# A change to a kernel

A Trainium2 kernel in Tile. Each change is traced through the code before it is run; then its result is given, and at the end why.

## The inputs

From the reference program:

~~~python
kernel_name = 'mk_gnn_preln_d2_gnn_r8_57db95'
~~~

The reference program's inputs, by name, type and shape:

~~~text
x: float32 [12500, 64]
src: int32 [200000]
dst: int32 [200000]
edge_attr_2: float32 [200000, 2]
edge_attr_64: float32 [200000, 64]
L0_gnn_u: float32 [1, 64]
L0_gnn_W1: float32 [128, 128]
L0_gnn_b1: float32 [128]
L0_gnn_W2: float32 [128, 64]
L0_gnn_b2: float32 [64]
L1_gnn_W_fc: float32 [64, 64]
L1_gnn_W_attn: float32 [1, 386]
L1_gnn_W_edge: float32 [2, 2]
L1_gnn_W_e2n: float32 [64, 2]
L1_gnn_W_m1: float32 [64, 64]
L1_gnn_W_m2: float32 [64, 64]
~~~

## The kernel

This version passes the check below. Parts that the changes do not touch are left out, as marked.

~~~python
from contextlib import ExitStack
import numpy as np
import concourse.bass as bass
import concourse.tile as tile
from concourse import mybir
from concourse._compat import with_exitstack
from concourse.masks import make_identity
F32 = mybir.dt.float32
F16 = mybir.dt.float16
BF16 = mybir.dt.bfloat16
I32 = mybir.dt.int32
AF = mybir.ActivationFunctionType
ALU = mybir.AluOpType
AX = mybir.AxisListType
PSUM = bass.MemoryType.PSUM
DRAM = bass.MemoryType.DRAM
P = 128
N = 12500
E = 200000
D = 64
H = 98
NP = P * H
T = 1563
EP = P * T
NTAB = NP + P
KT = 4
G4 = 4
C0 = 4
NEG = -1.0e38
MAGIC = 12582912.0
EPS = 1e-5
WN = 5
WG = 16
SG = WN * WG
R = 96
GB = R // WG
WB = 4
NBLK = 7
H1 = -(-(N - NBLK * R * WN) // P)
H2 = H - H1
N0 = P * H1
WC = WN * H
C1 = 32
ECAP = E * N0 // N + 1250
TA = -(-ECAP // P)
EPA = P * TA
GR = 8
ELOW = (E * N0 // N - 1250) // GR * GR
NR = (E - ELOW) // GR + 1
PADW = P + GR
W0 = 261
R1 = 68
WSC = 1024.0
def bc(ap, shape):
    return ap.to_broadcast(list(shape))
@with_exitstack
def gnn_kernel(ctx, tc, x, src, dstx, ea2, ea64, W1, b1, W2, b2, WfcT, wattn, Wedge, We2nT, Wm1, Wm2, pw, out,
               dbg=None):
    nc = tc.nc
    V, S, PE, PL, SY = nc.vector, nc.scalar, nc.tensor, nc.gpsimd, nc.sync
    cp = ctx.enter_context(tc.tile_pool(name="const", bufs=1))
    dr = ctx.enter_context(tc.tile_pool(name="dram", bufs=1, space=DRAM))
    def nodes(t):
        return (t[:N0, :].rearrange("(p h) f -> p h f", p=P), t[N0:NP, :].rearrange("(p h) f -> p h f", p=P))
    def part(views, c0, c1):
        return views[0][:, c0:c1, :] if c1 <= H1 else views[1][:, c0 - H1 : c1 - H1, :]
    tabs = [dr.tile([NTAB, 65], F32, name=f"tab{k}") for k in range(KT)]
    ztab = dr.tile([NTAB, 66], F32, name="ztab")
    etab = dr.tile([NTAB, 1], F32, name="etab")
    dE = dr.tile([EP + NP, 1], F32, name="dE")
    states = dr.tile([EPA + P, R1], F32, name="states")
    srcw = dr.tile([NR, P], I32, name="srcw")
    ea2w = dr.tile([NR, 2 * P], F32, name="ea2w")
    recd = dr.tile([NBLK * R, 4 * P], F32, name="recd")
    opd = dr.tile([NBLK * R // WB, P, WB * P], BF16, name="opd")
    ptd = dr.tile([NBLK * R // WB, P, WB * P], BF16, name="ptd")
    numt = dr.tile([NTAB, 65], F32, name="numt")
    attt = dr.tile([NTAB, 2], F32, name="attt")
    fst = dr.tile([NTAB, R1], F32, name="fst")
    tabv = [nodes(t) for t in tabs]
    zv, ev_ = nodes(ztab), nodes(etab)
    zs = cp.tile([P, H, 66], F32, name="zs")
    hT = cp.tile([P, NBLK, R], BF16, name="hT")
    cT = cp.tile([P, NBLK, R], F16, name="cT")
    cnt = cp.tile([P, H], F32, name="cnt")
    deg = cp.tile([P, H, 2], F32, name="deg")
    dsc = cp.tile([P, H1], I32, name="dsc")
    fin = cp.tile([P, H1], I32, name="fin")
    has = cp.tile([P, H1], F32, name="has")
    xn = cp.tile([P, H, D], F32, name="xn")
    NC0 = -(-T // W0)
    bad = cp.tile([P, NC0 + 1 + 2 * NBLK], F32, name="bad")
    badi = cp.tile([1, 1], I32, name="badi")
    V.memset(bad, 0.0)
    mid = ExitStack()
    mp = mid.enter_context(tc.tile_pool(name="mid", bufs=1))
    xbt = mp.tile([D, H, P], F32, name="xbt")
    l0 = ExitStack()
    l0.enter_context(tc.manual_schedule(engines={mybir.EngineType.SP}))
    lp = l0.enter_context(tc.tile_pool(name="l0", bufs=1))
    srci = lp.tile([P, T], I32, name="srci")
    sv0 = src[:EP].rearrange("(p t) -> p t", p=P)
    T0 = 64
    SY.dma_start(srci[:, :T0], sv0[:, :T0])
    pwt = cp.tile([P, 2], F32, name="pwt")
    SY.dma_start(pwt, pw)
    zero = zs.rearrange("p h f -> p (h f)")
    NZ = NTAB * 65 // P
    V.memset(zero, 0.0)
    def clear(k, pieces=4):
        tv = tabs[k].rearrange("(p h) f -> p (h f)", p=P)
        for c in range(pieces):
            a, b = NZ * c // pieces, NZ * (c + 1) // pieces
            SY.dma_start(tv[:, a:b], zero[:, a:b])
    NX = 12
    xbufs = [lp.tile([P, C0, 66], F32, name=f"xb{i}") for i in range(NX)]
    ea = ea64.rearrange("p (t f) -> p t f", f=D)
    def load(c):
        if c * C0 < T:
            w = min(C0, T - c * C0)
            SY.dma_start(xbufs[c % NX][:, :w, :D], ea[:, c * C0 : c * C0 + w, :])
    load(0)
    clear(0)
    load(1)
    load(2)
    clear(1)
    SY.dma_start(srci[:, T0:], sv0[:, T0:])
    for c in range(3, 6):
        load(c)
    clear(2)
    for c in range(6, 9):
        load(c)
    clear(3)
    for c in range(9, NX - 1):
        load(c)
    tab_of = [0] * 6 + [0, 1] * 6 + [0, 1, 2] * 6
    tab_of += [t % KT for t in range(T - len(tab_of))]
    ident = cp.tile([P, P], F32, name="ident")
    make_identity(nc, ident)
    tp = cp.tile([P, 1], F32, name="tp")
    PL.iota(tp, pattern=[[0, 1]], base=0, channel_multiplier=1, allow_small_or_imprecise_dtypes=True)
    io = cp.tile([P, P], F32, name="io")
    PL.iota(io, pattern=[[1, P]], base=0, channel_multiplier=0, allow_small_or_imprecise_dtypes=True)
    io490 = cp.tile([P, WC], F16, name="io490")
    PL.iota(io490, pattern=[[1, WC]], base=0, channel_multiplier=0, allow_small_or_imprecise_dtypes=True)
    for t in xbufs:
        V.memset(t[:, :, 64:65], 1.0)
        V.tensor_copy(t[:, :, 65:66], bc(pwt[:, None, 0:1], [P, C0, 1]))
    srcf = lp.tile([P, T], F32, name="srcf")
    V.tensor_copy(srcf[:, :T0], srci[:, :T0])
    trash = cp.tile([P, 1], F32, name="trash")
    V.tensor_scalar(trash, tp, float(NP), None, op0=ALU.add)
    iob = cp.tile([P, P], BF16, name="iob")
    V.tensor_copy(iob, io)
    idb = cp.tile([P, P], BF16, name="idb")
    V.tensor_copy(idb, ident)
    eps = cp.tile([P, 1], F32, name="eps")
    V.memset(eps, EPS)
    b2b = cp.tile([P, D], F32, name="b2b")
    w1s = cp.tile([P, P], F32, name="w1s")
    b1s = cp.tile([P, 1], F32, name="b1s")
    w2s = cp.tile([P, D], F32, name="w2s")
    wz = cp.tile([P, 67], F32, name="wz")
    vb = cp.tile([P, 2], F32, name="vb")
    mb = cp.tile([P, 2, D], F32, name="mb")
    mv = cp.tile([2, 2, D], F32, name="mv")
    w2c = cp.tile([P, D], F32, name="w2c")
    b2c = cp.tile([P, D], F32, name="b2c")
    def weights(wp_, ps0):
        SY.dma_start(b2b, bc(b2[None, :], [P, D]))
        SY.dma_start(w1s, W1)
        SY.dma_start(b1s, b1[:, None])
        SY.dma_start(w2s, W2)
        V.memset(wz, 0.0)
        V.memset(wz[D:, 66:67], 1.0 / D)
        SY.dma_start(wz[:D, :D], WfcT)
        blks = wp_.tile([D, 6], F32, name="blks")
        SY.dma_start(blks, wattn[0, : 6 * D].rearrange("(k f) -> f k", f=D))
        we = wp_.tile([2, 1], F32, name="we")
        SY.dma_start(we, wattn[0, 6 * D :][:, None])
        wed = wp_.tile([2, 2], F32, name="wed")
        SY.dma_start(wed, Wedge)
        we2 = wp_.tile([2, D], F32, name="we2")
        SY.dma_start(we2, We2nT)
        wm = wp_.tile([D, 2, D], F32, name="wm")
        SY.dma_start(wm[:, 0, :], Wm1)
        SY.dma_start(wm[:, 1, :], Wm2)
        yield 0.0
        yield 3.0
        red = wp_.tile([P, 2], F32, name="red")
        V.tensor_reduce(red[:, 0:1], w2s, axis=AX.X, op=ALU.add)
        V.tensor_scalar(red[:, 0:1], red[:, 0:1], 1.0 / D, None, op0=ALU.mult)
        V.tensor_scalar(w2c, w2s, red[:, 0:1], None, op0=ALU.subtract)
        V.tensor_reduce(red[:, 1:2], b2b, axis=AX.X, op=ALU.add)
        V.tensor_scalar(red[:, 1:2], red[:, 1:2], 1.0 / D, None, op0=ALU.mult)
        V.tensor_scalar(b2c, b2b, red[:, 1:2], None, op0=ALU.subtract)
        yield 1.0
        pt = ps0.tile([P, 512], F32, name="ptx")
        PE.transpose(pt[:D, :D], wz[:D, :D], ident[:D, :D])
        wfn = wp_.tile([D, D], F32, name="wfn")
        V.tensor_copy(wfn, pt[:D, :D])
        yield 3.0
        pq = ps0.tile([P, 512], F32, name="ptx")
        PE.matmul(pq[:D, 0:1], wfn, blks[:, 0:1], start=True, stop=True)
        PE.matmul(pq[:D, 1:2], wfn, blks[:, 3:4], start=True, stop=True)
        V.tensor_copy(wz[:D, D : D + 2], pq[:D, 0:2])
        yield 3.0
        pr = ps0.tile([P, 512], F32, name="ptx")
        PE.matmul(pr[:, 0:2], bc(we, [2, P]), wed, start=True, stop=True)
        PE.matmul(pr[:, 64:128], bc(wed[:, 0:1], [2, P]), we2, start=True, stop=True)
        PE.matmul(pr[:, 128:192], bc(wed[:, 1:2], [2, P]), we2, start=True, stop=True)
        V.tensor_copy(vb, pr[:, 0:2])
        V.tensor_copy(mb.rearrange("p a b -> p (a b)"), pr[:, 64:192])
        yield 3.0
        pw_ = ps0.tile([P, 512], F32, name="ptx")
        for k in range(2):
            PE.matmul(pw_[:2, k * D : (k + 1) * D], blks[:, k + 1 :: 3], wm[:, k, :], start=True, stop=True)
        V.tensor_copy(mv.rearrange("p a b -> p (a b)"), pw_[:2, : 2 * D])
        yield 3.0
    dpf = lp.tile([P, T], BF16, name="dpf")
    dhf = lp.tile([P, T], BF16, name="dhf")
    wp = l0.enter_context(tc.tile_pool(name="l0w", bufs=3))
    wq = l0.enter_context(tc.tile_pool(name="win", bufs=1))
    psr = l0.enter_context(tc.tile_pool(name="psr", bufs=2, space=PSUM))
    psy = l0.enter_context(tc.tile_pool(name="psy", bufs=2, space=PSUM))
    psh = l0.enter_context(tc.tile_pool(name="psh", bufs=1, space=PSUM))
    psx = l0.enter_context(tc.tile_pool(name="psx", bufs=3, space=PSUM))
    def place(pp, hh, v, tmp):
        m, b = tmp
        V.tensor_scalar(m, v, float(N0), None, op0=ALU.is_ge)
        V.tensor_scalar(b, v, 1.0 / H2, (0.5 - N0) / H2 - 0.5, op0=ALU.mult, op1=ALU.add)
        V.tensor_scalar(b, b, MAGIC, MAGIC, op0=ALU.add, op1=ALU.subtract)
        V.tensor_scalar(hh, v, 1.0 / H1, 0.5 / H1 - 0.5, op0=ALU.mult, op1=ALU.add)
        V.tensor_scalar(hh, hh, MAGIC, MAGIC, op0=ALU.add, op1=ALU.subtract)
        V.tensor_tensor(b, b, hh, op=ALU.subtract)
        V.tensor_tensor(b, b, m, op=ALU.mult)
        V.tensor_tensor(pp, b, hh, op=ALU.add)
        V.scalar_tensor_tensor(v, hh, -float(H1), v, op0=ALU.mult, op1=ALU.add)
        V.tensor_scalar(hh, hh, float(H1 - H2), float(H1 - N0), op0=ALU.mult, op1=ALU.add)
        V.tensor_tensor(hh, hh, m, op=ALU.mult)
        V.tensor_tensor(v, v, hh, op=ALU.add)
        V.scalar_tensor_tensor(v, b, -float(H2), v, op0=ALU.mult, op1=ALU.add)
    hist = psh.tile([P, 512], F32, name="hist")
    def side():
        yield from weights(wq, psx)
        SY.dma_start(xn[:, :H1, :], x[:N0, :].rearrange("(p h) f -> p h f", p=P))
        SY.dma_start(xn[:, H1:, :], x[N0:, :].rearrange("(p h) f -> p h f", p=P))
        for c in range(0, T, W0):
            w = min(W0, T - c)
            di = wq.tile([P, W0 + 1], I32, name="di0")
            a = dstx[c : c + 1]
            SY.dma_start(di[:, : w + 1], bass.AP(tensor=a.tensor, offset=a.offset, ap=[[T, P], [1, w + 1]]))
            vx = wq.tile([P, W0 + 1], F32, name="plx")
            v = vx[:, 1:]
            m, b, hh, pp = (wq.tile([P, W0], F32, name=f"pl{i}") for i in range(4))
            if c == 0:
                V.tensor_copy(srcf[:, T0:], srci[:, T0:])
# ... lines 258 to 261 left out
            V.tensor_copy(dpf[:, c : c + w], pp[:, :w])
            V.tensor_copy(dhf[:, c : c + w], v[:, :w])
            yield 5.0
        for t in range(T):
            op = wp.tile([P, P], BF16, name="op")
            V.tensor_scalar(op, iob, dpf[:, t : t + 1], None, op0=ALU.is_equal)
            oh = wp.tile([P, H], BF16, name="oh")
            V.tensor_scalar(oh, iob[:, :H], dhf[:, t : t + 1], None, op0=ALU.is_equal)
            PE.matmul(hist[:, :H], op, oh, start=(t == 0), stop=(t == T - 1))
            yield 0.32
        V.tensor_copy(cnt, hist[:, :H])
        tot = wq.tile([P, 4], F32, name="tot")
        V.tensor_reduce(tot[:, 0:1], cnt[:, :H1], axis=AX.X, op=ALU.add)
        V.tensor_reduce(tot[:, 1:2], cnt[:, H1:], axis=AX.X, op=ALU.add)
        tri = wq.tile([P, 2, P], F32, name="tri")
# ... lines 277 to 279 left out
        pb = psx.tile([P, 512], F32, name="ptx")
# ... lines 281 to 284 left out
        ends = wq.tile([P, H], F32, name="ends")
        ones = wq.tile([P, H], F32, name="ones")
# ... lines 287 to 291 left out
        el = wq.tile([P, 1], F32, name="el")
        V.memset(el, float(E))
        S.dma_start(etab[NP:, :], el)
        f = wq.tile([P, H1], F32, name="f")
        V.tensor_scalar(f, ends[:, :H1], -1.0, 0.0, op0=ALU.add, op1=ALU.max)
        V.tensor_scalar(fin, f, float(EPA - 1), None, op0=ALU.min)
        none = wq.tile([P, H1], F32, name="none")
        PL.iota(none, pattern=[[1, H1]], base=EP, channel_multiplier=H1, allow_small_or_imprecise_dtypes=True)
        V.tensor_tensor(f, ends[:, :H1], cnt[:, :H1], op=ALU.subtract)
        V.tensor_tensor(f, f, none, op=ALU.subtract)
        V.tensor_scalar(has, cnt[:, :H1], 0.0, None, op0=ALU.is_gt)
        V.tensor_tensor(f, f, has, op=ALU.mult)
        V.tensor_tensor(dsc, f, none, op=ALU.add)
        V.tensor_copy(deg[:, :, 1], cnt)
        V.tensor_scalar(bad[:, NC0 : NC0 + 1], ends[:, H1 - 1 : H1], float(EPA), None, op0=ALU.is_gt)
        yield 4.0
        for b in range(NBLK):
            n0 = N0 + b * R * WN
            en = wq.tile([R, 6], F32, name="en", bufs=2)
            S.dma_start(en[:, 0:1], etab[n0 - 1 : n0 - 1 + R * WN, :].rearrange("(r w) o -> r (w o)", w=WN)[:, 0:1])
            S.dma_start(en[:, 1:], etab[n0 : n0 + R * WN, :].rearrange("(r w) o -> r (w o)", w=WN))
            wr = wq.tile([R, 2], F32, name="wr", bufs=2)
# ... lines 314 to 320 left out
            ri = wq.tile([R, 1], I32, name="ri", bufs=2)
            V.tensor_scalar(ri, wr[:, 0:1], float(NR - 1), None, op0=ALU.min)
            sw = wq.tile([R, P], I32, name="sw")
            PL.indirect_dma_start(out=sw, out_offset=None, in_=srcw, in_offset=bass.IndirectOffsetOnAxis(ap=ri, axis=0))
            ew = wq.tile([R, 2 * P], F32, name="ew")
            PL.indirect_dma_start(out=ew, out_offset=None, in_=ea2w, in_offset=bass.IndirectOffsetOnAxis(ap=ri, axis=0))
            yield 1.0
            rec = wq.tile([R, 4, P], F32, name="rec")
            dl = rec[:, 0, :]
# ... lines 330 to 336 left out
            S.dma_start(recd[b * R : (b + 1) * R, :], rec.rearrange("r a e -> r (a e)"))
            yield 2.0
            pl = [wq.tile([R, P], F32, name=f"w{i}") for i in range(5)]
            V.tensor_copy(pl[0], sw)
# ... lines 341 to 346 left out
            px = psx.tile([P, 512], F32, name="ptx")
            for i, a in enumerate((2, 0, 3)):
                PE.transpose(px[:, i * R : (i + 1) * R], pl[a], ident[:R, :R])
            pT = wq.tile([P, R], F32, name="pT", bufs=2)
            S.copy(pT, px[:, :R])
            S.copy(hT[:, b, :], px[:, R : 2 * R])
            S.copy(cT[:, b, :], px[:, 2 * R : 3 * R])
            yield 4.0
            for i0 in range(0, R, WB):
                os = wq.tile([P, WB, P], BF16, name="os", bufs=3)
                ps = wq.tile([P, WB, P], BF16, name="ps", bufs=3)
                for i in range(WB):
                    V.tensor_scalar(os[:, i, :], iob, pT[:, i0 + i : i0 + i + 1], None, op0=ALU.is_equal)
                px = psx.tile([P, 512], F32, name="ptx")
                for i in range(WB):
                    PE.matmul(px[:, i * P : (i + 1) * P], os[:, i, :], idb, start=True, stop=True)
                S.copy(ps.rearrange("p a b -> p (a b)"), px[:, : WB * P])
                k = (b * R + i0) // WB
                S.dma_start(opd[k], os.rearrange("p a b -> p (a b)"))
                S.dma_start(ptd[k], ps.rearrange("p a b -> p (a b)"))
                yield 0.65
        bm = wq.tile([P, 2], F32, name="bm")
        V.tensor_reduce(bm[:, 0:1], bad, axis=AX.X, op=ALU.max)
        px = psx.tile([P, 512], F32, name="ptx")
        PE.transpose(px[:1, :P], bm[:, 0:1], ident)
        V.tensor_reduce(bm[:1, 1:2], px[:1, :P], axis=AX.X, op=ALU.max)
        V.tensor_scalar(badi, bm[:1, 1:2], 0.0, None, op0=ALU.is_gt)
    LNW = 7
    def norm():
        for c0 in range(0, H, LNW):
            w = LNW
            xs = xn[:, c0 : c0 + w, :]
            mn = wp.tile([P, w], F32, name="ln_m", bufs=2)
            V.tensor_reduce(mn, xs, axis=AX.X, op=ALU.add)
            V.tensor_scalar(mn, mn, 1.0 / D, None, op0=ALU.mult)
            xc = wp.tile([P, w, D], F32, name="ln_c", bufs=2)
            V.tensor_tensor(xc, xs, bc(mn[:, :, None], [P, w, D]), op=ALU.subtract)
            sq = wp.tile([P, w, D], F32, name="ln_s", bufs=2)
            S.activation(sq, xc, AF.Square)
            yield 1.5
            vr = wp.tile([P, w], F32, name="ln_v", bufs=2)
            V.tensor_reduce(vr, sq, axis=AX.X, op=ALU.add)
            S.activation(vr, vr, AF.Sqrt, bias=eps, scale=1.0 / D)
            V.reciprocal(vr, vr)
            S.activation(sq, xc, AF.Relu)
            V.tensor_tensor(zs[:, c0 : c0 + w, :D], sq, bc(vr[:, :, None], [P, w, D]), op=ALU.mult)
            V.tensor_tensor(xc, xc, bc(b2c[:, None, :], [P, w, D]), op=ALU.add)
            yield 2.0
            for j in range(0, w, 4):
                k = min(4, w - j)
                pt = psx.tile([P, 512], F32, name="ptx")
                for i in range(k):
                    PE.transpose(pt[:D, i * P : (i + 1) * P], xc[:, j + i, :], ident)
                S.copy(xbt[:, c0 + j : c0 + j + k, :].rearrange("p h n -> p (h n)"), pt[:D, : k * P])
    def spread():
        z1 = wq.tile([P, 256], F32, name="z1")
        V.memset(z1, 0.0)
        SY.dma_start(ztab[NP:, :], z1[:, :66])
        SY.dma_start(states[EPA:, :], z1[:, :R1])
        left = NP - N0 - NBLK * R * WN
        if left > 0:
            SY.dma_start(numt[NP - left : NP, :], z1[:left, :65])
            SY.dma_start(attt[NP - left : NP, :], z1[:left, :2])
        dv = dE[:EPA, :].rearrange("(p t) o -> p (t o)", p=P)
        for c in range(0, TA, 256):
            w = min(256, TA - c)
            SY.dma_start(dv[:, c : c + w], z1[:, :w])
        yield
        step = 512
        for r in range(0, NR, step):
            n = min(step, NR - r)
            a = src[ELOW + GR * r : ELOW + GR * r + 1]
            SY.dma_start(srcw[r : r + n, :], bass.AP(tensor=a.tensor, offset=a.offset, ap=[[GR, n], [1, P]]))
            a = ea2[2 * (ELOW + GR * r) : 2 * (ELOW + GR * r) + 1]
            yield
            SY.dma_start(ea2w[r : r + n, :], bass.AP(tensor=a.tensor, offset=a.offset, ap=[[2 * GR, n], [1, 2 * P]]))
            yield
    groups = [(t, min(G4, T - t)) for t in range(0, T, G4)]
    NGR = len(groups)
    sides = side()
    norms = norm()
    spr = spread()
    kept = {}
    def g_rows(g):
        t0, w = groups[g]
        pr = psr.tile([P, G4, P], F32, name="pr")
        for i in range(w):
            PE.transpose(pr[:, i, :], bc(srcf[:, t0 + i : t0 + i + 1], [P, P]), ident)
        kept[g, "r"] = pr
    def g_same(g):
        t0, w = groups[g]
        pr = kept.pop((g, "r"))
        same = wp.tile([P, G4, P], F32, name="same")
        V.tensor_tensor(same[:, :w], pr[:, :w], bc(srcf[:, t0 : t0 + w, None], [P, w, P]), op=ALU.is_equal)
        kept[g, "s"] = same
    def g_sum(g):
        t0, w = groups[g]
        same = kept.pop((g, "s"))
        xb = xbufs[(t0 // C0) % NX]
        py = psy.tile([P, G4, 66], F32, name="py")
        for i in range(w):
            PE.matmul(py[:, i, :], same[:, i, :], xb[:, (t0 + i) % C0, :], start=True, stop=True)
        y = wp.tile([P, G4, 66], F32, name="y", bufs=5)
        S.copy(y[:, :w].rearrange("p a b -> p (a b)"), py[:, :w].rearrange("p a b -> p (a b)"))
        kept[g, "y"] = y
    def g_add(g):
        t0, w = groups[g]
        y = kept.pop((g, "y"))
        ix = wp.tile([P, G4], F32, name="ix", bufs=4)
        V.tensor_scalar(ix[:, :w], y[:, :w, 65], pwt[:, 1:2], None, op0=ALU.is_lt)
        V.scalar_tensor_tensor(ix[:, :w], srcf[:, t0 : t0 + w], trash, ix[:, :w], op0=ALU.subtract, op1=ALU.mult)
        ixi = wp.tile([P, G4], I32, name="ixi", bufs=5)
        V.tensor_scalar(ixi[:, :w], ix[:, :w], trash, None, op0=ALU.add)
        for i in range(w):
            PL.indirect_dma_start(
                out=tabs[tab_of[t0 + i]], out_offset=bass.IndirectOffsetOnAxis(ap=ixi[:, i : i + 1], axis=0),
                in_=y[:, i, :65], in_offset=None, compute_op=ALU.add)
    owed = 0.0
    done_side = done_norm = False
    for gi in range(NGR + 3):
        for lag, f in ((0, g_rows), (1, g_same), (2, g_sum), (3, g_add)):
            if 0 <= gi - lag < NGR:
                f(gi - lag)
        if gi + NX - 1 - 2 < NGR and gi >= 2:
            load(gi - 2 + NX - 1)
        if gi >= 10:
            next(spr, None)
        if gi < 3:
            continue
        owed += 2.9
        while owed > 0 and not (done_side and done_norm):
            if not done_norm and (gi % 12 == 11 or done_side) and gi > 24:
                for _ in range(2):
                    c = next(norms, None)
                    done_norm = c is None
                    owed -= c or 0.0
                if not done_side:
                    break
            elif not done_side:
                c = next(sides, None)
                done_side = c is None
                owed -= c or 0.0
            else:
                break
        if done_side:
            owed = 0.0
    for g in (sides, norms, spr):
        for _ in g:
# ... lines 495 to 497 left out
    tpool = m2.enter_context(tc.tile_pool(name="tabin", bufs=3))
    gp = m2.enter_context(tc.tile_pool(name="grp", bufs=3))
    psA = m2.enter_context(tc.tile_pool(name="psA", bufs=2, space=PSUM))
    psB = m2.enter_context(tc.tile_pool(name="psB", bufs=1, space=PSUM))
    psC = m2.enter_context(tc.tile_pool(name="psC", bufs=2, space=PSUM))
    psD = m2.enter_context(tc.tile_pool(name="psD", bufs=2, space=PSUM))
    psE = m2.enter_context(tc.tile_pool(name="psE", bufs=1, space=PSUM))
    scat = []
    ca = [(c, min(4, H1 - c)) for c in range(0, H1, 4)]
    cb = [(c, min(4, H - c)) for c in range(H1, H, 4)]
    cols = []
    while ca or cb:
        cols += ca[:2] + cb[:1]
        ca, cb = ca[2:], cb[1:]
    def st_load(g):
        c0, w = cols[g]
        parts = []
        for k in range(KT):
            tk = tpool.tile([P, 4, 65], F32, name=f"tk{k}")
            (SY if k % 2 == 0 else S).dma_start(tk[:, :w], part(tabv[k], c0, c0 + w))
            parts.append(tk)
        kept[g, "parts"] = parts
    def st_cat(g):
        c0, w = cols[g]
# ... lines 522 to 524 left out
        cat = gp.tile([P, 4, P], F32, name="cat")
        S.copy(cat[:, :w, :D], zs[:, c0 : c0 + w, :D])
        V.tensor_tensor(cat[:, :w, D:], q[0][:, :w, :D], q[2][:, :w, :D], op=ALU.add)
        V.tensor_tensor(deg[:, c0 : c0 + w, 0:1], q[0][:, :w, D:], q[2][:, :w, D:], op=ALU.add)
        pa = psA.tile([P, 512], F32, name="pa")
        for i in range(w):
            PE.transpose(pa[:, i * P : (i + 1) * P], cat[:, i, :], ident)
        h_ = gp.tile([P, 512], F32, name="h_")
        S.copy(h_[:, : w * P], pa[:, : w * P])
        kept[g, "h"] = h_
    def st_w1(g):
        c0, w = cols[g]
        n = w * P
        pb = psB.tile([P, 512], F32, name="pb")
        PE.matmul(pb[:, :n], w1s, kept.pop((g, "h"))[:, :n], start=True, stop=True)
        h1 = gp.tile([P, 512], F32, name="h1")
        S.activation(h1[:, :n], pb[:, :n], AF.Relu, bias=b1s)
        kept[g, "h1"] = h1
    def st_w2(g):
        c0, w = cols[g]
        n = w * P
        h1 = kept.pop((g, "h1"))
        pc = psC.tile([P, 512], F32, name="pc")
        PE.matmul(pc[:D, :n], w2c, h1[:, :n], start=True, stop=True)
        px = psE.tile([P, 4, D], F32, name="px")
        for i in range(w):
            PE.matmul(px[:, i, :], h1[:, i * P : (i + 1) * P], w2s, start=True, stop=True)
        xc = gp.tile([D, 512], F32, name="xc")
        V.tensor_tensor(xc[:, :n], pc[:D, :n], xbt[:, c0 : c0 + w, :].rearrange("p h n -> p (h n)"), op=ALU.add)
        q = gp.tile([P, 512], F32, name="q")
# ... lines 555 to 559 left out
    def st_z(g):
        c0, w = cols[g]
        q = kept.pop((g, "q"))
        pz = psD.tile([P, 4, P], F32, name="pz")
# ... lines 564 to 566 left out
        rs = gp.tile([P, 4], F32, name="rs")
# ... lines 568 to 578 left out
    NG = len(cols)
# ... lines 580 to 589 left out
    ep = ctx.enter_context(tc.tile_pool(name="edge", bufs=1))
    gt = ctx.enter_context(tc.tile_pool(name="gath", bufs=4))
    st = ctx.enter_context(tc.tile_pool(name="small", bufs=3))
    psf = ctx.enter_context(tc.tile_pool(name="psF", bufs=1, space=PSUM))
    src1 = src[:EPA].rearrange("(p t) -> p t", p=P)
    ea21 = ea2[: 2 * EPA].rearrange("(p t c) -> p t c", p=P, c=2)
    base = ep.tile([P, TA], F32, name="base")
    flag = ep.tile([P, TA], BF16, name="flag")
    sing = ep.tile([P, 4], F32, name="sing")
    fixi = ep.tile([P, 1], I32, name="fixi")
    kcol = ep.tile([P, 1], F32, name="kcol")
    carry = [ep.tile([P, R1], F32, name=f"carry{i}") for i in range(2)]
# ... lines 602 to 608 left out
    def fetch1(ci):
        if ci < len(chunks):
            t0, w = chunks[ci]
            si = gt.tile([P, C1], I32, name="si")
            SY.dma_start(si[:, :w], src1[:, t0 : t0 + w])
            e2 = gt.tile([P, C1, 2], F32, name="e2")
            SY.dma_start(e2[:, :w, :], ea21[:, t0 : t0 + w, :])
            ids[ci] = si, e2
    def gather(ci):
        if ci >= len(chunks):
            return
        t0, w = chunks[ci]
        g = gt.tile([P, C1 + 1, R1], F32, name="g")
        for i in range(w):
            PL.indirect_dma_start(
                out=g[:, i + 1, :66], out_offset=None, in_=ztab,
                in_offset=bass.IndirectOffsetOnAxis(ap=ids[ci][0][:, i : i + 1], axis=0))
        gs[ci] = g
# ... lines 627 to 629 left out
    ini = st.tile([P, 66], F32, name="ini", bufs=1)
    ine = st.tile([P, 1], F32, name="ine", bufs=1)
    d0 = st.tile([P, 1], I32, name="d0", bufs=1)
# ... lines 633 to 638 left out
    mq = mo.enter_context(tc.tile_pool(name="mom", bufs=1))
    mw = mo.enter_context(tc.tile_pool(name="momw", bufs=2))
    pm = mo.enter_context(tc.tile_pool(name="psM", bufs=1, space=PSUM))
    pmu = pm.tile([P, 512], F32, name="pmu")
    for h in range(H):
        PE.matmul(pmu[:2, :D], deg[:, h, :], zs[:, h, :D], start=(h == 0), stop=(h == H - 1))
    mu = mq.tile([2, D], F32, name="mu")
    S.activation(mu, pmu[:2, :D], AF.Copy, scale=1.0 / E)
    mub = mq.tile([P, D], F32, name="mub")
    pmb = pm.tile([P, 512], F32, name="pmb")
    PE.matmul(pmb[:, :D], bc(ident[:2, 1:2], [2, P]), mu, start=True, stop=True)
    V.tensor_copy(mub, pmb[:, :D])
    pk = pm.tile([P, 512], F32, name="pk")
    MB = 7
    for c0 in range(0, H, MB):
        sc = mw.tile([P, MB, 3, D], F32, name="sc")
# ... lines 655 to 661 left out
    ms = mq.tile([2, 3, D], F32, name="ms")
    S.activation(ms.rearrange("p a b -> p (a b)"), pk[:2, : 3 * D], AF.Copy, scale=1.0 / E)
    df_, mk = ms[:, 0, :], ms[:, 1:, :]
    dt = mq.tile([2, 2, D], F32, name="dt")
# ... lines 666 to 671 left out
    sg = mq.tile([2, 2, D], F32, name="sg")
    S.activation(sg, mk, AF.Sign)
    V.tensor_tensor(mk, mk, sg, op=ALU.mult)
# ... lines 675 to 678 left out
    V.tensor_tensor(mk, mk, sg, op=ALU.mult)
    V.tensor_tensor(mk, mk, mv, op=ALU.mult)
    ks = mq.tile([2, 1], F32, name="ks")
    V.tensor_reduce(ks, mk.rearrange("p a b -> p (a b)"), axis=AX.X, op=ALU.add)
    on1 = mq.tile([2, P], F32, name="on1")
# ... lines 684 to 686 left out
    s3 = ep.tile([P, 3, H], BF16, name="s3")
    sr = mq.tile([P, 2, H], F32, name="sr")
# ... lines 689 to 695 left out
    eq = mq.tile([P, TA], F32, name="eq")
    df = mq.tile([P, TA], F32, name="df")
    di = mq.tile([P, TA], I32, name="di")
    dpi = mq.tile([P, TA], I32, name="dpi")
    SY.dma_start(di, dstx[1 : EPA + 1].rearrange("(p t) -> p t", p=P))
    S.dma_start(dpi, dstx[:EPA].rearrange("(p t) -> p t", p=P))
    V.tensor_copy(df, di)
    V.tensor_tensor(eq, df, dpi, op=ALU.is_equal)
    V.tensor_scalar(flag, eq, 1.0, -NEG, op0=ALU.subtract, op1=ALU.mult)
    V.tensor_tensor_scan(base, eq, base, ini[:, 65:66], op0=ALU.mult, op1=ALU.add)
    V.tensor_scalar(base, base, kcol, None, op0=ALU.add)
    V.tensor_copy(sing[:, 0:1], eq[:, 0:1])
    V.tensor_tensor(sing[:, 1:2], df[:, 0:1], df[:, TA - 1 : TA], op=ALU.is_equal)
    V.tensor_tensor(sing[:, 1:2], sing[:, 1:2], sing[:, 0:1], op=ALU.mult)
    lim = mq.tile([P, 4], F32, name="lim")
# ... lines 711 to 720 left out
    ap_ = win.enter_context(tc.tile_pool(name="amat", bufs=2))
    aw = win.enter_context(tc.tile_pool(name="aw", bufs=3))
    ar_ = win.enter_context(tc.tile_pool(name="arow", bufs=1))
    psg = win.enter_context(tc.tile_pool(name="psg", bufs=2, space=PSUM))
    psw = win.enter_context(tc.tile_pool(name="psw", bufs=3, space=PSUM))
    pso = win.enter_context(tc.tile_pool(name="pso", bufs=1, space=PSUM))
    pst = win.enter_context(tc.tile_pool(name="pst", bufs=1, space=PSUM))
    wts = {}
    def logits(b):
        sT = ar_.tile([P, R], F32, name="sT", bufs=2)
        junk = ar_.tile([P, H], BF16, name="junk")
        pend = []
        def select():
            i, g, j = pend.pop(0)
            V.scalar_tensor_tensor(junk, iob[:, :H], hT[:, b, i : i + 1], g[:, j * H : (j + 1) * H],
                                   op0=ALU.is_equal, op1=ALU.mult, accum_out=sT[:, i : i + 1])
        pts = {}
        def fetch(k):
            if k < R // WB:
                pts[k] = aw.tile([P, WB, P], BF16, name="pts", bufs=4)
                SY.dma_start(pts[k].rearrange("p a b -> p (a b)"), ptd[b * R // WB + k])
# ... lines 742 to 744 left out
        for i in range(R):
            j = i % WB
            if j == 0:
                fetch(i // WB + 2)
                g = psg.tile([P, 512], F32, name="pg")
            for k in range(3):
                PE.matmul(g[:, j * H : (j + 1) * H], pts[i // WB][:, j, :], s3[:, k, :], start=(k == 0), stop=(k == 2))
            pend.append((i, g, j))
            if len(pend) > 3:
                select()
            yield
        while pend:
            select()
        wts[b, "s"] = sT
    def softmax(b):
        n0 = N0 + b * R * WN
        sT = wts.pop((b, "s"))
        rec = ar_.tile([R, 4, P], F32, name="rec1")
        SY.dma_start(rec.rearrange("r a e -> r (a e)"), recd[b * R : (b + 1) * R, :])
        d5 = ar_.tile([R, 2, WN], F32, name="d5", bufs=2)
        SY.dma_start(d5[:, 0, :], ztab[n0 : n0 + R * WN, 65:66].rearrange("(r w) o -> r (w o)", w=WN))
        V.tensor_scalar(d5[:, 0, :], d5[:, 0, :], kcol[:R], None, op0=ALU.add)
        ps = pst.tile([P, 512], F32, name="pst_")
        PE.transpose(ps[:R, :P], sT, ident)
        a = ar_.tile([R, P], F32, name="arow_a")
        V.tensor_tensor(a, ps[:R, :P], rec[:, 1, :], op=ALU.add)
        mk = ar_.tile([R, WN, P], F32, name="mk5")
        for w in range(WN):
            V.tensor_scalar(mk[:, w, :], rec[:, 0, :], float(w), None, op0=ALU.is_equal)
        tm = ar_.tile([R, WN, P], F32, name="tm5")
        t1 = ar_.tile([R, P], F32, name="arow_t")
        V.tensor_tensor(tm, mk, bc(d5[:, 0, :, None], [R, WN, P]), op=ALU.mult)
        V.tensor_reduce(t1, tm.rearrange("r w e -> r e w"), axis=AX.X, op=ALU.add)
        V.tensor_tensor(a, a, t1, op=ALU.add)
        V.scalar_tensor_tensor(a, a, 0.01, a, op0=ALU.mult, op1=ALU.max)
# ... lines 780 to 784 left out
        V.tensor_tensor(a, a, t1, op=ALU.subtract)
        V.tensor_scalar(a, a, 0.0, None, op0=ALU.min)
        S.activation(a, a, AF.Exp)
        PE.transpose(ps[:, P : P + R], a, ident[:R, :R])
        w16 = ar_.tile([P, 2, R], F16, name="w16")
        wf = ar_.tile([P, 2, R], F32, name="wf", bufs=2)
        V.tensor_scalar(wf[:, 1, :], ps[:, P : P + R], WSC, None, op0=ALU.mult)
        V.tensor_copy(w16[:, 0, :], wf[:, 1, :])
        V.tensor_copy(wf[:, 0, :], w16[:, 0, :])
# ... lines 794 to 796 left out
        at = ar_.tile([R, WN, 2], F32, name="at", bufs=2)
# ... lines 798 to 802 left out
    def sums(b):
        wf = wts[b, "w"]
        ops = {}
        def fetch(k):
            if k < R // WB:
                ops[k] = aw.tile([P, WB, P], BF16, name="ops", bufs=4)
                SY.dma_start(ops[k].rearrange("p a b -> p (a b)"), opd[b * R // WB + k])
        fetch(0)
        fetch(1)
        prep, pend = {}, []
        def product(i):
            W, hd = prep.pop(i)
            pw3 = psw.tile([P, 512], F32, name="pw3")
            for k in range(2):
                PE.matmul(pw3[:, :WC], W[:, k, :], hd, start=(k == 0), stop=(k == 1))
            pend.append((i, pw3))
        def evac():
            i, pw3 = pend.pop(0)
            q = i % WG
            if q == 0:
                wts["A"] = ap_.tile([P, H, SG], F32, name="A")
            A = wts["A"]
            S.copy(A[:, :, q * WN : (q + 1) * WN], pw3[:, :WC].rearrange("p (h w) -> p h w", w=WN))
            if q < WG - 1:
                return
            gg = (b * R + i) // WG
            po = pso.tile([P, 512], F32, name="po")
            def prod(h):
                PE.matmul(po[:SG, :65], A[:, h, :], zs[:, h, :65], start=(h == 0), stop=(h == H - 1))
            def outp():
                o = aw.tile([SG, 65], F32, name="onum")
                S.activation(o, po[:SG, :65], AF.Copy, scale=1.0 / WSC)
                SY.dma_start(numt[N0 + gg * SG : N0 + (gg + 1) * SG, :], o)
            for h in range(H):
                late.append(lambda h=h: prod(h))
            late.append(outp)
        for i in range(R + 4):
            if i < R:
                if i % WB == 0:
                    fetch(i // WB + 2)
                W = aw.tile([P, 2, P], F16, name="W", bufs=4)
                for k in range(2):
                    S.activation(W[:, k, :], ops[i // WB][:, i % WB, :], AF.Copy, scale=wf[:, k, i : i + 1])
                hd = aw.tile([P, WC], F16, name="hd", bufs=4)
                V.tensor_scalar(hd, io490, cT[:, b, i : i + 1], None, op0=ALU.is_equal)
                prep[i] = W, hd
# ... lines 849 to 855 left out
            if i < R:
                yield
    def windows():
        for _ in logits(0):
            yield
        softmax(0)
        yield
        for b in range(NBLK):
            a = sums(b)
            c = logits(b + 1) if b + 1 < NBLK else iter(())
            for _ in a:
                next(c, None)
                yield
            for _ in c:
                pass
            if b + 1 < NBLK:
                softmax(b + 1)
                yield
        while late:
            late.pop(0)()
    NU = R + 1 + NBLK * R + NBLK - 1
# ... lines 877 to 883 left out
    def advance(frac):
        nonlocal made
        while made < NU * frac:
            if next(units, 0) == 0:
                break
            made += 1
    for ci, (t0, w) in enumerate(chunks):
# ... lines 891 to 896 left out
        u = st.tile([P, C1], F32, name="u")
# ... lines 898 to 900 left out
        att = st.tile([P, C1], F32, name="att")
        V.scalar_tensor_tensor(att[:, :w], u[:, :w], 0.01, u[:, :w], op0=ALU.mult, op1=ALU.max)
        M = st.tile([P, C1 + 1], F32, name="M")
# ... lines 904 to 909 left out
        ar = st.tile([P, 2, C1 + 1], F32, name="ar")
# ... lines 911 to 914 left out
        ex = st.tile([P, 2, C1 + 1], F32, name="ex")
# ... lines 916 to 934 left out
    fp = ctx.enter_context(tc.tile_pool(name="fix", bufs=1))
    K = 67
    pf = psf.tile([P, 512], F32, name="pf")
    pt = pf[:, : 3 * P].rearrange("p (a b) -> p a b", a=3)
    fl = fp.tile([P, 1], F32, name="fl")
# ... lines 940 to 943 left out
    tr = fp.tile([K, 3, P], F32, name="tr")
    V.tensor_copy(tr.rearrange("p a b -> p (a b)"), pt[:K, :3, :].rearrange("p a b -> p (a b)"))
    mu_ = fp.tile([K, P + 1], F32, name="mu_")
    V.memset(mu_[:, 0:1], NEG)
    V.tensor_tensor_scan(mu_[:, 1:], tr[:, 2, :], tr[:, 1, :], NEG, op0=ALU.add, op1=ALU.max)
    fx = fp.tile([K, 2, P], F32, name="fx")
# ... lines 950 to 954 left out
    up = fp.tile([K, P + 1], F32, name="up")
# ... lines 956 to 960 left out
    rowf = fp.tile([P, R1], F32, name="rowf")
    PL.indirect_dma_start(out=rowf, out_offset=None, in_=states,
                          in_offset=bass.IndirectOffsetOnAxis(ap=fixi, axis=0))
    cf = fp.tile([P, 8], F32, name="cf")
# ... lines 965 to 974 left out
    op_ = ctx.enter_context(tc.tile_pool(name="outp", bufs=2))
    ov = (out[:N0, :].rearrange("(p h) f -> p h f", p=P), out[N0:NP, :].rearrange("(p h) f -> p h f", p=P))
    nv, av = nodes(numt), nodes(attt)
    def finish(c0, w, num, at, den):
        o = op_.tile([P, 7, D], F32, name="o")
        o2 = op_.tile([P, 7, D], F32, name="o2")
        V.tensor_tensor(o[:, :w], bc(at[:, :, 0:1], [P, w, D]), bc(mb[:, 0:1, :], [P, w, D]), op=ALU.mult)
        V.tensor_tensor(o2[:, :w], bc(at[:, :, 1:2], [P, w, D]), bc(mb[:, 1:2, :], [P, w, D]), op=ALU.mult)
        V.tensor_tensor(o[:, :w], o[:, :w], num, op=ALU.add)
        V.tensor_tensor(o[:, :w], o[:, :w], o2[:, :w], op=ALU.add)
        V.tensor_tensor(o[:, :w], o[:, :w], bc(den[:, :, None], [P, w, D]), op=ALU.mult)
        V.tensor_tensor(o[:, :w], o[:, :w], xn[:, c0 : c0 + w, :], op=ALU.add)
        SY.dma_start(part(ov, c0, c0 + w), o[:, :w])
    for c0 in range(H1, H, 7):
        w = min(7, H - c0)
        r = op_.tile([P, 7, 65], F32, name="rw")
        SY.dma_start(r[:, :w], part(nv, c0, c0 + w))
        a = op_.tile([P, 7, 2], F32, name="ra")
        SY.dma_start(a[:, :w], part(av, c0, c0 + w))
        rc = op_.tile([P, 7], F32, name="rcw")
# ... lines 995 to 997 left out
    for c0 in range(0, H1, 7):
        w = min(7, H1 - c0)
        r = op_.tile([P, 7, R1], F32, name="r")
# ... lines 1001 to 1003 left out
        rc = op_.tile([P, 7], F32, name="rc")
# ... lines 1005 to 1007 left out
    with tc.If(nc.values_load(badi[0:1, 0:1], min_val=0, max_val=1)):
        with tc.tile_pool(name="any", bufs=2) as qp, tc.tile_pool(name="psAny", bufs=1, space=PSUM) as qs:
            z0 = qp.tile([P, 11, R1], F32, name="z0", bufs=1)
# ... lines 1011 to 1014 left out
            with tc.For_i(0, T, 1) as t:
                si = qp.tile([P, 2], I32, name="qsi")
                SY.dma_start(si[:, 0:1], sv0[:, bass.ds(t, 1)])
                SY.dma_start(si[:, 1:2], dstx[1:].rearrange("(p t) -> p t", p=P)[:, bass.ds(t, 1)])
                e2 = qp.tile([P, 1, 2], F32, name="qe2")
                SY.dma_start(e2, ea2[: 2 * EP].rearrange("(p t c) -> p t c", p=P, c=2)[:, bass.ds(t, 1), :])
                zr = qp.tile([P, 66], F32, name="qzr")
                PL.indirect_dma_start(out=zr, out_offset=None, in_=ztab,
                                      in_offset=bass.IndirectOffsetOnAxis(ap=si[:, 0:1], axis=0))
                zd = qp.tile([P, 66], F32, name="qzd")
                PL.indirect_dma_start(out=zd, out_offset=None, in_=ztab,
                                      in_offset=bass.IndirectOffsetOnAxis(ap=si[:, 1:2], axis=0))
                old = qp.tile([P, R1], F32, name="qold")
                PL.indirect_dma_start(out=old, out_offset=None, in_=fst,
                                      in_offset=bass.IndirectOffsetOnAxis(ap=si[:, 1:2], axis=0))
                a = qp.tile([P, 6], F32, name="qa")
# ... lines 1031 to 1036 left out
                pq = qs.tile([P, 512], F32, name="pq")
                PE.transpose(pq[:, :P], bc(a[:, 5:6], [P, P]), ident)
                PE.transpose(pq[:, P : 2 * P], bc(a[:, 0:1], [P, P]), ident)
                same = qp.tile([P, 2, P], F32, name="qsame")
# ... lines 1041 to 1044 left out
                new = qp.tile([P, R1], F32, name="qnew")
# ... lines 1046 to 1049 left out
                y = qp.tile([P, R1], F32, name="qy")
# ... lines 1051 to 1053 left out
                ps = qs.tile([P, 512], F32, name="pqs")
# ... lines 1055 to 1059 left out
            for c0 in list(range(0, H1, 7)) + list(range(H1, H, 7)):
                w = min(7, (H1 if c0 < H1 else H) - c0)
                r = qp.tile([P, 7, R1], F32, name="qr")
                SY.dma_start(r[:, :w], part(fv, c0, c0 + w))
                rc = qp.tile([P, 7], F32, name="qrc")
# ... lines 1065 to 1067 left out
_INS = ["x", "src", "dstx", "ea2", "ea64", "W1", "b1", "W2", "b2", "WfcT", "wattn", "Wedge", "We2nT", "Wm1", "Wm2", "pw"]
OUT = (NP, D)
# ... lines 1070 to 1087 left out
def kernel(**inputs):
# ... lines 1089 to 1093 left out
    for name in _INS:
        arrays[f"in_{name}"] = a[name]
        args.append(nc.dram_tensor(f"in_{name}", a[name].shape, mybir.dt.from_np(a[name].dtype), kind="ExternalInput").ap())
    args.append(nc.dram_tensor("out_0", OUT, F32, kind="ExternalOutput").ap())
# ... lines 1098 to 1102 left out
~~~

## The check

Each version is built for the chip and then run in the instruction-level simulator with its race detector on. The run must end, and the outputs must be finite and agree with the reference within bounds. A version can fail by a data race, a semaphore race, a deadlock, NaN or inf, wrong values, a read of memory that it has not written, or a refusal by the build. The simulator fills memory that was never written with NaN and refuses most reads of bytes that still belong to an earlier tile. Tile gives a tile its slot at its first write; tiles of one tag take their slots in the order in which the code first writes them, while other ready work may be reordered; a deadlock over slots is found when the kernel is built.

## Change 1, to the kernel above

~~~diff
--- before.py
+++ after.py
@@ -8,6 +8,7 @@
 F32 = mybir.dt.float32
 F16 = mybir.dt.float16
 BF16 = mybir.dt.bfloat16
+F8 = mybir.dt.float8e4
 I32 = mybir.dt.int32
 AF = mybir.ActivationFunctionType
 ALU = mybir.AluOpType
@@ -48,8 +49,11 @@
 ELOW = (E * N0 // N - 1250) // GR * GR
 NR = (E - ELOW) // GR + 1
 PADW = P + GR
+COST_H, COST_O, COST_D = 0.16, 0.65, 0.65
+RATE = 2.3
 W0 = 261
 R1 = 68
+DBG = 1
 WSC = 1024.0
 def bc(ap, shape):
     return ap.to_broadcast(list(shape))
@@ -72,8 +76,9 @@
     srcw = dr.tile([NR, P], I32, name="srcw")
     ea2w = dr.tile([NR, 2 * P], F32, name="ea2w")
     recd = dr.tile([NBLK * R, 4 * P], F32, name="recd")
-    opd = dr.tile([NBLK * R // WB, P, WB * P], BF16, name="opd")
-    ptd = dr.tile([NBLK * R // WB, P, WB * P], BF16, name="ptd")
+    opd = dr.tile([NBLK * R // WB, P, WB * P], F8, name="opd")
+    ptd = dr.tile([NBLK * R // WB, P, WB * P], F8, name="ptd")
+    hdd = dr.tile([NBLK * R // 2, P, 2 * WC], F8, name="hdd")
     numt = dr.tile([NTAB, 65], F32, name="numt")
     attt = dr.tile([NTAB, 2], F32, name="attt")
     fst = dr.tile([NTAB, R1], F32, name="fst")
@@ -81,7 +86,6 @@
     zv, ev_ = nodes(ztab), nodes(etab)
     zs = cp.tile([P, H, 66], F32, name="zs")
     hT = cp.tile([P, NBLK, R], BF16, name="hT")
-    cT = cp.tile([P, NBLK, R], F16, name="cT")
     cnt = cp.tile([P, H], F32, name="cnt")
     deg = cp.tile([P, H, 2], F32, name="deg")
     dsc = cp.tile([P, H1], I32, name="dsc")
@@ -106,12 +110,13 @@
     SY.dma_start(pwt, pw)
     zero = zs.rearrange("p h f -> p (h f)")
     NZ = NTAB * 65 // P
-    V.memset(zero, 0.0)
-    def clear(k, pieces=4):
+    ZP = 20
+    V.memset(zero[:, : NZ // ZP + 1], 0.0)
+    def clear(k, c0, c1):
         tv = tabs[k].rearrange("(p h) f -> p (h f)", p=P)
-        for c in range(pieces):
-            a, b = NZ * c // pieces, NZ * (c + 1) // pieces
-            SY.dma_start(tv[:, a:b], zero[:, a:b])
+        for c in range(c0, c1):
+            a, b = NZ * c // ZP, NZ * (c + 1) // ZP
+            SY.dma_start(tv[:, a:b], zero[:, : b - a])
     NX = 12
     xbufs = [lp.tile([P, C0, 66], F32, name=f"xb{i}") for i in range(NX)]
     ea = ea64.rearrange("p (t f) -> p t f", f=D)
@@ -120,20 +125,21 @@
             w = min(C0, T - c * C0)
             SY.dma_start(xbufs[c % NX][:, :w, :D], ea[:, c * C0 : c * C0 + w, :])
     load(0)
-    clear(0)
+    clear(0, 0, ZP)
     load(1)
+    clear(1, 0, ZP)
     load(2)
-    clear(1)
-    SY.dma_start(srci[:, T0:], sv0[:, T0:])
-    for c in range(3, 6):
+    load(3)
+    clear(2, 0, ZP)
+    load(4)
+    load(5)
+    load(6)
+    clear(3, 0, ZP)
+    for c in range(7, NX - 1):
         load(c)
-    clear(2)
-    for c in range(6, 9):
-        load(c)
-    clear(3)
-    for c in range(9, NX - 1):
-        load(c)
-    tab_of = [0] * 6 + [0, 1] * 6 + [0, 1, 2] * 6
+    for c in range(T0, T, 375):
+        SY.dma_start(srci[:, c : min(c + 375, T)], sv0[:, c : min(c + 375, T)])
+    tab_of = [0] * 3 + [0, 1] * 2 + [0, 1, 2] * 2
     tab_of += [t % KT for t in range(T - len(tab_of))]
     ident = cp.tile([P, P], F32, name="ident")
     make_identity(nc, ident)
@@ -218,7 +224,7 @@
         V.tensor_copy(mv.rearrange("p a b -> p (a b)"), pw_[:2, : 2 * D])
         yield 3.0
     dpf = lp.tile([P, T], BF16, name="dpf")
-    dhf = lp.tile([P, T], BF16, name="dhf")
+    dhf = lp.tile([P, T], F32, name="dhf")
     wp = l0.enter_context(tc.tile_pool(name="l0w", bufs=3))
     wq = l0.enter_context(tc.tile_pool(name="win", bufs=1))
     psr = l0.enter_context(tc.tile_pool(name="psr", bufs=2, space=PSUM))
@@ -243,8 +249,9 @@
     hist = psh.tile([P, 512], F32, name="hist")
     def side():
         yield from weights(wq, psx)
-        SY.dma_start(xn[:, :H1, :], x[:N0, :].rearrange("(p h) f -> p h f", p=P))
-        SY.dma_start(xn[:, H1:, :], x[N0:, :].rearrange("(p h) f -> p h f", p=P))
+        for c in list(range(0, H1, 8)) + list(range(H1, H, 8)):
+            e = min(c + 8, H1 if c < H1 else H)
+            SY.dma_start(xn[:, c:e, :], part(nodes(x), c, e))
         for c in range(0, T, W0):
             w = min(W0, T - c)
             di = wq.tile([P, W0 + 1], I32, name="di0")
@@ -265,10 +272,11 @@
         for t in range(T):
             op = wp.tile([P, P], BF16, name="op")
             V.tensor_scalar(op, iob, dpf[:, t : t + 1], None, op0=ALU.is_equal)
-            oh = wp.tile([P, H], BF16, name="oh")
-            V.tensor_scalar(oh, iob[:, :H], dhf[:, t : t + 1], None, op0=ALU.is_equal)
-            PE.matmul(hist[:, :H], op, oh, start=(t == 0), stop=(t == T - 1))
-            yield 0.32
+            oh = wp.tile([P, 2, H], BF16, name="oh")
+            S.activation(oh[:, 0, :], iob[:, :H], AF.Abs, bias=dhf[:, t : t + 1], scale=-1.0)
+            S.activation(oh[:, 1, :], oh[:, 0, :], AF.Relu, bias=1.0, scale=-1.0)
+            PE.matmul(hist[:, :H], op, oh[:, 1, :], start=(t == 0), stop=(t == T - 1))
+            yield COST_H
         V.tensor_copy(cnt, hist[:, :H])
         tot = wq.tile([P, 4], F32, name="tot")
         V.tensor_reduce(tot[:, 0:1], cnt[:, :H1], axis=AX.X, op=ALU.add)
@@ -350,21 +358,29 @@
             pT = wq.tile([P, R], F32, name="pT", bufs=2)
             S.copy(pT, px[:, :R])
             S.copy(hT[:, b, :], px[:, R : 2 * R])
-            S.copy(cT[:, b, :], px[:, 2 * R : 3 * R])
+            cT = wq.tile([P, R], F32, name="cT", bufs=2)
+            S.copy(cT, px[:, 2 * R : 3 * R])
             yield 4.0
             for i0 in range(0, R, WB):
-                os = wq.tile([P, WB, P], BF16, name="os", bufs=3)
-                ps = wq.tile([P, WB, P], BF16, name="ps", bufs=3)
+                os = wq.tile([P, WB, P], F8, name="os", bufs=3)
+                ps = wq.tile([P, WB, P], F8, name="ps", bufs=3)
                 for i in range(WB):
-                    V.tensor_scalar(os[:, i, :], iob, pT[:, i0 + i : i0 + i + 1], None, op0=ALU.is_equal)
+                    V.tensor_scalar(os[:, i, :], iob, pT[:, i0 + i : i0 + i + 1], None, op0=ALU.is_equal, saturate=False)
                 px = psx.tile([P, 512], F32, name="ptx")
                 for i in range(WB):
                     PE.matmul(px[:, i * P : (i + 1) * P], os[:, i, :], idb, start=True, stop=True)
-                S.copy(ps.rearrange("p a b -> p (a b)"), px[:, : WB * P])
+                S.copy(ps.rearrange("p a b -> p (a b)"), px[:, : WB * P], saturate=False)
                 k = (b * R + i0) // WB
                 S.dma_start(opd[k], os.rearrange("p a b -> p (a b)"))
                 S.dma_start(ptd[k], ps.rearrange("p a b -> p (a b)"))
-                yield 0.65
+                yield COST_O
+                for i in range(0, WB, 2):
+                    hd = wq.tile([P, 2, WC], F8, name="hd8", bufs=3)
+                    for j in range(2):
+                        V.tensor_scalar(hd[:, j, :], io490, cT[:, i0 + i + j : i0 + i + j + 1], None,
+                                        op0=ALU.is_equal, saturate=False)
+                    S.dma_start(hdd[(b * R + i0 + i) // 2], hd.rearrange("p a b -> p (a b)"))
+                    yield COST_D
         bm = wq.tile([P, 2], F32, name="bm")
         V.tensor_reduce(bm[:, 0:1], bad, axis=AX.X, op=ALU.max)
         px = psx.tile([P, 512], F32, name="ptx")
@@ -412,7 +428,7 @@
             w = min(256, TA - c)
             SY.dma_start(dv[:, c : c + w], z1[:, :w])
         yield
-        step = 512
+        step = 256
         for r in range(0, NR, step):
             n = min(step, NR - r)
             a = src[ELOW + GR * r : ELOW + GR * r + 1]
@@ -471,9 +487,9 @@
             load(gi - 2 + NX - 1)
         if gi >= 10:
             next(spr, None)
-        if gi < 3:
+        if gi < 10:
             continue
-        owed += 2.9
+        owed += RATE
         while owed > 0 and not (done_side and done_norm):
             if not done_norm and (gi % 12 == 11 or done_side) and gi > 24:
                 for _ in range(2):
@@ -490,6 +506,7 @@
                 break
         if done_side:
             owed = 0.0
+            print("side done", gi, NGR) if DBG else None
     for g in (sides, norms, spr):
         for _ in g:
             pass
@@ -737,7 +754,7 @@
         pts = {}
         def fetch(k):
             if k < R // WB:
-                pts[k] = aw.tile([P, WB, P], BF16, name="pts", bufs=4)
+                pts[k] = aw.tile([P, WB, P], F8, name="pts", bufs=4)
                 SY.dma_start(pts[k].rearrange("p a b -> p (a b)"), ptd[b * R // WB + k])
         fetch(0)
         fetch(1)
@@ -805,10 +822,17 @@
         ops = {}
         def fetch(k):
             if k < R // WB:
-                ops[k] = aw.tile([P, WB, P], BF16, name="ops", bufs=4)
+                ops[k] = aw.tile([P, WB, P], F8, name="ops", bufs=4)
                 SY.dma_start(ops[k].rearrange("p a b -> p (a b)"), opd[b * R // WB + k])
+        hds = {}
+        def fetchh(k):
+            if k < R // 2:
+                hds[k] = aw.tile([P, 2, WC], F8, name="hds", bufs=5)
+                SY.dma_start(hds[k].rearrange("p a b -> p (a b)"), hdd[b * R // 2 + k])
         fetch(0)
         fetch(1)
+        fetchh(0)
+        fetchh(1)
         prep, pend = {}, []
         def product(i):
             W, hd = prep.pop(i)
@@ -843,9 +867,9 @@
                 W = aw.tile([P, 2, P], F16, name="W", bufs=4)
                 for k in range(2):
                     S.activation(W[:, k, :], ops[i // WB][:, i % WB, :], AF.Copy, scale=wf[:, k, i : i + 1])
-                hd = aw.tile([P, WC], F16, name="hd", bufs=4)
-                V.tensor_scalar(hd, io490, cT[:, b, i : i + 1], None, op0=ALU.is_equal)
-                prep[i] = W, hd
+                if i % 2 == 0:
+                    fetchh(i // 2 + 2)
+                prep[i] = W, hds[i // 2][:, i % 2, :]
             for _ in range(-(-H // (WG - 3))):
                 if late:
                     late.pop(0)()
~~~

### Trace

1. The diff, in order.
- New names: `F8`, `COST_H, COST_O, COST_D`, `RATE = 2.3`, `DBG`.
- `opd`, `ptd` become F8. `hdd` is a new DRAM tile [336, 128, 980] in F8. The const tile `cT` goes.
- The memset of `zero` shrinks to `NZ // ZP + 1` columns; `clear` writes 20 pieces, each from the start of `zero`.
- Prologue order of `load`/`clear`; the rest of `srci` is fetched in 375-column pieces after them; `tab_of` is shorter.
- `dhf` becomes F32; `xn` arrives in 8-column pieces through `part(nodes(x), ...)`.
- Histogram `oh` is built by two ScalarE activations in [P, 2, H].
- `cT` moves to the `win` pool (F32, 2 bufs); `os`/`ps` become F8; tag `hd8` (3 bufs) is written to `hdd`.
- `step` 512 to 256; side work starts at `gi >= 10` instead of 3, at 2.3 per group instead of 2.9; a build-time print.
- `pts`, `ops` F8; tag `hds` (5 bufs) replaces the computed `hd`.

2. Does `clear` read beyond the memset? NTAB = 12544 + 128 = 12672, so NZ = 12672*65/128 = 6435. Pieces are 321 or 322 columns (6435/20 = 321.75), and `V.memset(zero[:, : NZ // ZP + 1], 0.0)` covers 322. Piece 19 ends at 6435. Each table is fully zeroed. Closed.

3. Did something else need the old zeros of `zs`? `norm` writes `zs[:, c0 : c0 + w, :D]` for all 98 columns before `st_cat` reads `:D`. Column 64 is read later by `sums` (`zs[:, h, :65]`); its writer would be in `st_z` or near `s3`, partly left out. Nothing printed shows a read of the old zeros there.

4. `xn` pieces: H1 = ceil((12500-3360)/128) = 72, H2 = 26, N0 = 9216. The first list runs 0..64 with e up to 72, which `part` sends to view 0; the second runs 72, 80, 88, 96 with e up to 98, sent to view 1 with offsets 0..26. All of `xn` is written. Closed.

5. Histogram: |dhf - h| then relu(1 - that) gives 1 at equality and 0 elsewhere for integers; the differences are small integers, exact in BF16. The Trainium skill says an ACTIVATE computes `func(scale * in + bias)`, with bias an immediate or a [128,1] pointer. `dhf[:, t : t + 1]` is such a pointer, and F32. The slices of `oh` form a plain read-after-write inside one tile, which gets its wait. Closed.

6. F8 one-hots hold only 0 and 1, exact. Engines: VectorE and ScalarE write them to SBUF, DMAs keep the dtype both ways, TensorE reads F8 with BF16 (`idb`, `s3`) or F16 (`W`) on the other side. Whether the builder allows that mix, and `saturate=False`, the Trainium skill does not say; no finding.

7. `hdd` indices: the write is `(b * R + i0 + i) // 2` with i = 0, 2; the read is `b * R // 2 + k`, k = 0..47. Block 0 writes rows 0..47; block 6 writes 288..335. They match, and column i % 2 of the pair matches j. `hds` slots: at even i the code writes k = i/2 + 2, which needs tile i/2 - 3, last used by product(i-5). The old `hd` with 4 bufs likely had product(i-4) traced before iteration i, so five slots likely suffice. Closed, the exact lag being among the left-out lines.

8. Space: the l0 period changes by +3126 (`dhf`) - 1344 (`cT` const) - 3072 (`os`, `ps`) + 588 (`oh`) + 768 (`cT`) + 2940 (`hd8`), about 3 KB. In the window phase the pools shrink. Growth is small.

9. The side schedule. `srcf` has two writers: `V.tensor_copy(srcf[:, :T0], srci[:, :T0])` in the prologue, T0 = 64, and inside `side`, `if c == 0: V.tensor_copy(srcf[:, T0:], srci[:, T0:])`. The second is traced only when the generator gets past `weights`. Is that still before the first reader of column 64?
The reader is `g_rows(g)`, which transposes `bc(srcf[:, t0 + i : t0 + i + 1], [P, P])`. With G4 = 4, groups 0..15 use columns 0..63 and group 16 uses 64..67. `g_rows(16)` has lag 0, so it is traced at the top of trip gi = 16, before that trip's side work.

10. Yields before the copy: `weights` yields 0, 3, 1, 3, 3, 3, 3, in total 16. The eighth `next` runs the `xn` loads and the c = 0 body with the copy. By hand, from gi = 10:
- gi 10: owed 2.3; yields 0 and 3; -0.7.
- gi 11: 1.6; yields 1 and 3; -2.4. (The norm branch needs gi > 24.)
- gi 12: -0.1; nothing.
- gi 13: 2.2; yield 3; -0.8.
- gi 14: 1.5; yield 3; -1.5.
- gi 15: 0.8; yield 3 (the seventh); -2.2.
- gi 16: 0.1; the eighth `next` traces the copy.
So the copy is traced in trip 16, after `g_rows(16)` of the same trip. With the old numbers the eighth call needs 2.9*(gi-2) > 16, that is gi = 8, eight trips early.

11. Could scheduling rescue it? Dependencies follow the traced order: the transpose precedes the copy in the code, so the copy becomes a write after that read and must wait for it. No earlier write of `srcf[:, 64:68]` exists, since the prologue copy covers only `:T0`. The later arrival of `srci` does not matter here. The four transposes of group 16 therefore read four columns that nothing has written, on every schedule. `srcf` already has its slot, so the tile is live; its bytes hold the NaN fill.

12. What follows: `pr` for group 16 becomes NaN. `g_same(16)` runs at gi = 17, with the copy then traced; comparing against NaN gives no match, so `same` would be zero and 512 edges would drop out of the aggregation. So even if the read were tolerated, values would be wrong. The first event is the read itself.

13. Other places: `dpf`/`dhf` are read only after their whole loop in `side`; `spread` in 256-row steps covers NR, and leftovers are drained by the `for g in (sides, norms, spr)` loop. Nothing further.

14. Weighing: step 10 is certain and comes early; the F8 operand mix is only an unknown. The forecast is a failure by a read of never-written bytes of `srcf` in group 16's transposes, with NaN in `pr` and lost edges as its consequences.

Verdict before the run: it reads memory that it has not written, or goes out of bounds (chance of passing: 4 in 100).

### Result

The version produced NaN or inf.

~~~text
NonfiniteError: pr_785 has 65536 nan elements, 100%
~~~

## Trying a fix

Steps 10 and 11 found it: `pr_785` is likely group 16's `pr`, whose 65536 elements are 128 x 4 x 128; 100% NaN fits four unwritten columns. The copy must be traced before `g_rows(16)`; opening `side` with it keeps the later start.

~~~diff
--- before.py
+++ after.py
@@ -249,4 +249,5 @@
     hist = psh.tile([P, 512], F32, name="hist")
     def side():
+        V.tensor_copy(srcf[:, T0:], srci[:, T0:])
         yield from weights(wq, psx)
         for c in list(range(0, H1, 8)) + list(range(H1, H, 8)):
@@ -261,6 +262,4 @@
             v = vx[:, 1:]
             m, b, hh, pp = (wq.tile([P, W0], F32, name=f"pl{i}") for i in range(4))
-            if c == 0:
-                V.tensor_copy(srcf[:, T0:], srci[:, T0:])
             V.tensor_copy(vx[:, : w + 1], di[:, : w + 1])
             V.scalar_tensor_tensor(m[:, :w], vx[:, :w], 0.0, v[:, :w], op0=ALU.add, op1=ALU.is_gt,
~~~

The first `next(sides)` falls in trip 10, so the copy is traced six trips before `g_rows(16)`, whose transposes now wait for it. The `srci` pieces are issued in the prologue, and no tile or slot is added. The risk is a second fault in the F8 or `hdd` path that the NaN stopped the run from reaching, and a left-out line below the removed `if` that belonged to it, which is unlikely. Chance of passing: 85 in 100.

The patched version passed the check.

The run confirms the cure: the NaN is gone and outputs agree; the patched version was not run on a chip. It also bears out that no left-out line belonged to the removed `if`. Nothing of the change is given up, but one copy still makes group 16 wait for all four later `srci` pieces. The copy remains tied to the start of `side`, so a start after trip 15 would reopen the fault.

## Why change 1 failed

Dependencies follow the traced order, so a copy traced after a read cannot feed it; here the check's NaN fill showed such a read. Before the change, `side` started at `gi` 3 with 2.9 per trip: 2.9*6 = 17.4 passes 16 in trip 8, ahead of `g_rows(16)`. A chip would be harmed: group 16 would transpose stale SBUF bytes, so its `same` is wrong unless they happen to hold the right indices (not run).

The trace in hindsight. The forecast was right about the failure and its cause; its verdict named a read of unwritten memory, where the check reported NaN. Steps 9 to 11 decided it, and their yield costs, trip budget and old trip 8 recount. Step 12 is off in one point: "The first event is the read itself" is false as the check reports it; the read went through and the NaN in `pr` was reported. Its lost edges were never reached (not run). Step 1's "`tab_of` is shorter" holds only for its opening list: the next line fills `tab_of` to T entries in both versions. Step 6's doubt is settled: the failing version reached the simulator, so its build accepted the mixed operands and `saturate=False`. Steps 3 and 7 leaned on left-out lines; the patched version, which keeps those parts, passed, and no second fault showed.

To carry over. When a change delays or slows interleaved generator work, count its yields to the trip where each part of a buffer that it fills is written. That write must be traced before the part's first reader: in an earlier trip, or earlier within the same trip.
